# A change to a kernel

A Trainium2 kernel in raw Bass. Each change is traced through the code before it is run; then its result is given, and at the end why.

## The inputs

From the reference program:

~~~python
kernel_name = 'mk_prb_d1_jaxref_r4_42e5b3'
~~~

The reference program's inputs, by name, type and shape:

~~~text
L0_attn_x: float32 [8, 512, 256]
L0_attn_in_proj_w: float32 [512, 256]
L0_attn_in_proj_b: float32 [512]
L0_attn_conv_w: float32 [256, 1, 4]
L0_attn_conv_b: float32 [256]
L0_attn_bc_w: float32 [32, 256]
L0_attn_bc_b: float32 [32]
L0_attn_dt_w: float32 [256, 256]
L0_attn_dt_b: float32 [256]
L0_attn_A_log: float32 [256, 16]
L0_attn_D: float32 [256]
L0_attn_out_w: float32 [256, 256]
L0_attn_out_b: float32 [256]
L0_attn_ln_g: float32 [256]
L0_attn_ln_b: float32 [256]
L0_ffn_rw1: float32 [256, 256]
L0_ffn_rb1: float32 [256]
L0_ffn_rw2: float32 [256, 8]
L0_ffn_rb2: float32 [8]
L0_ffn_we1: float32 [8, 256, 1024]
L0_ffn_be1: float32 [8, 1024]
L0_ffn_we2: float32 [8, 1024, 256]
L0_ffn_be2: float32 [8, 256]
~~~

## The kernel

This version passes the check below. Parts that the changes do not touch are left out, as marked.

~~~python
from contextlib import ExitStack
import concourse.bass as bass
from concourse import mybir
from concourse.alu_op_type import AluOpType as ALU
ACT = mybir.ActivationFunctionType
AX = mybir.AxisListType
F32 = mybir.dt.float32
BF16 = mybir.dt.bfloat16
I32 = mybir.dt.int32
P = 128
B, L, D = 8, 512, 256
KD = D // P
NST, TAPS = 16, 4
E, H, TOPK = 8, 1024, 2
KH = H // P
TOK = B * L
TT = TOK // P
TB = L // P
EPS = 1e-5
MT = TOPK * TOK // P + E - 1
STEPS = 9
assert STEPS * B - 1 == MT
MC = MT + 3
PARTS = 96
BW = H + D
# ... lines 26 to 36 stand in the diff
def build(nc, x, cols, rows, wmix, wroute, brows, we1, we2, consts, constb, out):
    ctx = ExitStack()
    with ctx:
        def sb(name, shape, dt=F32):
            return ctx.enter_context(nc.sbuf_tensor(name, shape, dt))
# ... lines 42 to 51 stand in the diff
        wm = sb("wm", [P, KD, NW])
        col = sb("col", [P, NCOL])
        aneg = col[:, C_AL:C_AL + KD * NST].rearrange("p (k n) -> p k n", k=KD)
        gam = sb("gam", [P, D])
# ... lines 56 to 63 stand in the diff
        wslot = sb("wslot", [P, MC])
        stat = sb("stat", [P, TB, 6])
        mv = sb("mv", [P, TB, 2])
        rstd = sb("rstd", [P, TB])
        ring = sb("ring", [P, RING, KD, L])
        da = sb("da", [P, DECAYS, KD, L])
        xx = sb("xx", [P, 2, KD, L])
# ... lines 71 to 84 stand in the diff
        rt_i = sb("rt_i", [P, TB], I32)
        scrap = sb("scrap", [P, 4])
        rt_t = sb("rt_t", [P, TB])
        RSQ = 12
# ... lines 89 to 110 left out
        def flat(a):
            return a.rearrange("p k l -> p (k l)")
# ... lines 113 to 116 left out
        mv1 = head[:, 6 * TT:8 * TT].rearrange("p (t s) -> p t s", s=2)
# ... lines 118 to 126 stand in the diff
        rv = [gs, dtt]
        wr = th[:, 0:KD * 264].rearrange("p (k n) -> p k n", k=KD)
# ... lines 129 to 146 left out
        s_const_stage2 = sem("s_const_stage2")
# ... lines 148 to 157 left out
        with nc.Block() as block:
# ... lines 159 to 189 left out
                def statistics(n):
                    if n % 2 == 0:
                        dve.wait_ge(s_x[n // 2], 16)
                    for t in range(n * TB, n * TB + TB):
                        dve.bn_stats(stat1[:, t, :], xall[:, t, :]).then_inc(s_stats, 1)
                    dve.wait_ge(s_stats, n * TB + TB)
                    for t in range(n * TB, n * TB + TB):
                        dve.bn_aggr(mv1[:, t, :], stat1[:, t, :]).then_inc(s_meanvar, 1)
                def invert(piece):
                    at = slice(piece * 2 * TB, (piece + 1) * 2 * TB)
                    dve.wait_ge(s_meanvar, (piece + 1) * 2 * TB)
                    rsqrt(dve, rstd1[:, at], mv1[:, at, 1], ti1[:, at], tf1[:, at], s_rsqrt, piece * RSQ)
# ... lines 202 to 267 left out
            def _(act):
# ... lines 269 to 271 left out
                act.dma_start(gam[:, :], rows[0:D].partition_broadcast(P)).then_inc(s_const_rows, 16)
                act.dma_start(rowb, rows[D:2 * D + E].partition_broadcast(P)).then_inc(s_const_rows, 16)
# ... lines 274 to 280 stand in the diff
                        act.wait_ge(s_turned, h * 4 + 2 * q + k + 1)
                        act.activation(xtb[q][:, k, :], psum[f"up{k}"][:, :], ACT.Copy).then_inc(s_xt_copied, 1)
# ... lines 283 to 310 left out
        lg, rank, beats, top0, top1, incl, slot, tmp, nslot = et[:9]
# ... lines 312 to 314 left out
        both = th[:, P:2 * P].bitcast(BF16)
# ... lines 316 to 322 left out
        CH = 8
# ... lines 324 to 332 left out
        s_counts = sem("s_counts")
# ... lines 334 to 340 left out
        s_sum = sem("s_sum")
        s_scanned = sem("s_scanned")
# ... lines 343 to 345 left out
        s_xtok = sem("s_xtok")
        s_fr_ready = sem("s_fr_ready")
        s_fr_read = sem("s_fr_read")
        s_tap0 = sem("s_tap0")
# ... lines 350 to 367 stand in the diff
        s_ln_stats = sem("s_ln_stats")
# ... lines 369 to 381 left out
        CT = KD * (TAPS - 1)
# ... lines 383 to 400 stand in the diff
                    sync.dma_start(xtok[:, :, :], xn_v[b]).then_inc(s_xtok, 16)
# ... lines 402 to 410 left out
                def load_w1(b, i):
                    j, q = b * STEPS + i, i % WBUF
                    e = sync.value_load(te_i[0:1, bass.ds(j, 1)], min_val=0, max_val=E - 1)
                    if positive(b) or i >= WBUF:
# ... lines 415 to 435 stand in the diff
                    pool.wait_ge(s_tables, 2)
                    if j > 0:
                        pool.wait_ge(s_x_turned, j)
                    pool.indirect_dma_start(xg[:, :], None, xn_d[:, :],
                                            bass.IndirectOffsetOnAxis(ap=gid[:, j:j + 1], axis=0)).then_inc(s_gathered, 16)
# ... lines 441 to 447 stand in the diff
                                            bounds_check=TOK - 1, oob_is_err=False,
                                            compute_op=ALU.add).then_inc(s_scattered, 16)
                def add_state(b, i, r):
# ... lines 451 to 453 left out
# ... lines 454 to 460 stand in the diff
                    pool.tensor_tensor(xtok[:, :, :], xtok[:, :, :],
                                       gam[:, :].unsqueeze(1).to_broadcast([P, TB, D]), ALU.mult).then_inc(s_ln_scaled, 1)
# ... lines 463 to 466 left out
                def step(b, i, prev=None, last=False):
# ... lines 468 to 472 left out
                    if not (last and i == STEPS - 1):
# ... lines 474 to 480 stand in the diff
                pool.wait_ge(s_const_rows, 48)
                n = [0]
                def link(ins):
                    n[0] += 1
                    ins.then_inc(s_bias_step, 1)
                    pool.wait_ge(s_bias_step, n[0])
# ... lines 487 to 516 left out
# ... lines 517 to 531 stand in the diff
                pool.wait_ge(s_out_rows, 16 * 2 * B)
            @block.scalar
            def _(act):
# ... lines 535 to 549 left out
                def gate_in(b, m, f):
                    if positive(b) and m == 0:
                        act.wait_ge(s_y_gated, b)
                    act.wait_ge(s_fr_ready, f + 1)
                    act.activation(gs[:, m, :], psum["fr"][:, :], ACT.Silu,
                                   bias=col[:, C_INB + KD + m:C_INB + KD + m + 1]).then_inc(s_fr_read, 1)
                def conv_act(b):
                    act.wait_ge(s_taps, (b + 1) * CT)
# ... lines 558 to 579 stand in the diff
                                   bias=col[:, C_DTB + m:C_DTB + m + 1]).then_inc(s_fr_read, 1)
                def exp_dt(b):
                    act.wait_ge(s_softplus, b * 4 + 2)
                    act.activation(sp[:, :, :], sp[:, :, :], ACT.Exp, scale=-1.0).then_inc(s_softplus, 1)
                def ln_dt(b):
# ... lines 585 to 592 stand in the diff
                    for m in range(KD):
                        act.activation(y[:, m, :], xc[:, m, :], ACT.Copy, scale=col[:, C_D + m:C_D + m + 1]).then_inc(s_y_start, 1)
                def decay(b, i, r):
# ... lines 596 to 627 left out
                def normalise(b):
                    act.wait_ge(s_ln_shift, b + 1)
# ... lines 630 to 669 stand in the diff
# ... lines 670 to 680 left out
# ... lines 681 to 700 stand in the diff
                dve.wait_ge(s_a, 1)
                dve.tensor_scalar(aneg, aneg, -1.0, None, ALU.mult).then_inc(s_a, 1)
                dve.wait_ge(s_pad, 1)
                def tap(b, m, t):
# ... lines 705 to 708 left out
# ... lines 709 to 728 stand in the diff
                    dve.wait_ge(s_softplus, b * 4 + 4)
                    dve.scalar_tensor_tensor(dtt[:, :, :], xsv, 0.0, sp[:, :, :], ALU.max, ALU.add).then_inc(s_dt, 1)
# ... lines 731 to 779 stand in the diff
                    dve.wait_ge(s_a, 2)
                    dve.wait_ge(s_ln_stats, counted)
                    for j in range(TB):
                        dve.bn_aggr(mv[:, j, :], stat[:, j, :]).then_inc(s_ln_meanvar, 1)
                def invert(b, n):
                    if n == 0:
                        dve.wait_ge(s_ln_meanvar, b * TB + TB)
                    rsqrt_part(dve, n, rstd[:, :], mv[:, :, 1], rt_i[:, :], rt_t[:, :], s_ln_rsqrt, b * RSQ)
                def shift(b):
# ... lines 789 to 832 stand in the diff
                    ins.then_inc(s_link, 1)
                    dve.wait_ge(s_link, steps[0])
# ... lines 835 to 863 left out
                dve.tensor_tensor(l01[:, 0:TT], af[:, TT:2 * TT], af[:, 0:TT], ALU.subtract).then_inc(s_diff, 1)
                for m in range(KD):
# ... lines 866 to 872 stand in the diff
                link(dve.tensor_tensor(tmp, cnt.unsqueeze(2).to_broadcast([P, E, TT]),
# ... lines 874 to 876 left out
# ... lines 877 to 883 stand in the diff
                    link(dve.tensor_reduce(slotf[:, k * TT:(k + 1) * TT], tmp.rearrange("p e t -> p t e"), AX.X, ALU.add))
# ... lines 885 to 896 left out
                def one_hot(i, q, first=False):
# ... lines 898 to 908 left out
                    if q == 0:
                        dve.wait_ge(s_tile_onehot, i * 2 + 1)
                        dve.tensor_tensor(ov[q][:, :, 0, :], oa[q],
                                          idv[:, bass.ts(i * 2, CH)].unsqueeze(2).to_broadcast([P, CH, MC]),
                                          ALU.mult).then_inc(s_ids_in[0], 1)
                for q in range(2):
# ... lines 915 to 922 stand in the diff
                big = nslot_big.rearrange("p (c e) -> p c e", e=E)
# ... lines 924 to 930 left out
                dve.tensor_copy(wslot[:, :], psum["up0"][:, MC:2 * MC]).then_inc(s_tables, 1)
# ... lines 932 to 954 stand in the diff
                dve.wait_ge(s_ln_rsqrt, B * RSQ)
# ... lines 956 to 962 left out
            def _(pe):
                def project(at, rows_out, f, src):
                    if positive(f):
                        pe.wait_ge(s_fr_read, f)
                    for k in range(KD):
                        mm = pe.matmul(psum["fr"][0:rows_out, :], wm[:, k, at:at + rows_out], src[:, k, :],
                                       start=(k == 0), stop=(k == KD - 1))
                    mm.then_inc(s_fr_ready, 1)
                def proj_in(b, m, f):
                    if m == 0:
                        pe.wait_ge(s_xnt, b * 16 + 16)
# ... lines 974 to 1011 stand in the diff
                        pe.wait_ge(s_hidden, j * 2 - 1)
                    for k in range(KD):
                        mm = pe.transpose(tr_x[:, k * P:(k + 1) * P], xg[:, k * P:(k + 1) * P], ident[:, :])
                    mm.then_inc(s_x_turned, 1)
                def expert(j):
                    return pe.value_load(te_i[0:1, bass.ds(j, 1)], min_val=0, max_val=E - 1)
# ... lines 1018 to 1034 left out
                def down(j, e, half):
# ... lines 1036 to 1043 left out
                    for k in range(half * KH // 2, (half + 1) * KH // 2):
# ... lines 1045 to 1091 stand in the diff
                def chunk(i, q, first, last):
# ... lines 1093 to 1112 left out
                for h in range(2):
# ... lines 1114 to 1130 stand in the diff
    import ml_dtypes
# ... lines 1132 to 1135 left out
    def by_part(v):
# ... lines 1137 to 1144 stand in the diff
    brows[E, H:BW] = a["attn_out_b"]
    lay = {
        "x": a["attn_x"].reshape(TOK, D),
        "cols": np.concatenate([by_part(a["attn_in_proj_b"]), a["attn_conv_w"].reshape(KD, P, TAPS).transpose(1, 0, 2).reshape(P, -1),
                                by_part(a["attn_conv_b"]), by_part(a["attn_dt_b"]), by_part(a["attn_D"]),
# ... lines 1150 to 1156 stand in the diff
        "we2": a["ffn_we2"],
# ... lines 1158 to 1162 left out
        np.eye(P, dtype=np.float32), one * p, one * np.arange(MC, dtype=np.float32),
# ... lines 1164 to 1169 left out
    for name in _ORDER:
        v = np.ascontiguousarray(lay[name])
        arrays[f"in_{name}"] = v
        args.append(nc.dram_tensor(f"in_{name}", v.shape, mybir.dt.from_np(v.dtype), kind="ExternalInput").ap())
# ... lines 1174 to 1177 left out
~~~

## The check

Each version is built for the chip and then run in the instruction-level simulator with its race detector on. The run must end, and the outputs must be finite and agree with the reference within bounds. A version can fail by a data race, a semaphore race, a deadlock, NaN or inf, wrong values, a read of memory that it has not written, or a refusal by the build. The simulator fills memory that was never written with NaN and refuses most reads of bytes that still belong to an earlier tile.

## Change 1, to the kernel above

~~~diff
--- before.py
+++ after.py
@@ -26,11 +26,12 @@
 WBUF = 3
 RING = 4
 DECAYS = 4
+REPS = 3
 HBUF = 2
-assert NST % RING == 0
 assert STEPS % WBUF == 0
 C_INB, C_CW, C_CB, C_DTB, C_D, C_AL, C_RB1, C_BCB, NCOL = 0, 4, 12, 14, 16, 18, 50, 52, 53
-W_IN, W_BC, W_DT, W_OUT, NW = 0, 512, 608, 864, 1120
+NBC = 2 * NST
+W_IN, W_BC, W_DT, W_OUT, NW = 0, 512, 544, 800, 1056
 K_ID, K_IOTA, K_J, K_128, K_RST, K_TOK, K_PAD, NK = 0, 128, 256, 256 + MC, 288 + MC, 544 + MC, 576 + MC, 577 + MC
 def held(eng, value):
     return value if isinstance(value, int) else eng.to_reg(value)
@@ -42,10 +43,13 @@
         def sem(name):
             return ctx.enter_context(nc.semaphore(name))
         psum = {n: ctx.enter_context(nc.psum_tensor("ps_" + n, [P, 512], F32))
-                for n in ("up0", "up1", "yx", "bb", "bc", "fr")}
+                for n in ("up0", "up1", "yx", "fr")}
+        u = ctx.enter_context(nc.psum_tensor("ps_u", [P, KD, L], F32))
+        psum["before"], psum["totals"] = u[:, 0, :], u[:, 1, :]
         drive = ctx.enter_context(nc.psum_tensor("ps_drive", [P, KD, L], F32))
         psum["tr0"], psum["tr1"] = drive[:, 0, :], drive[:, 1, :]
         xn_d = nc.dram_tensor("xn_scratch", [TOK, D], F32, kind="Internal").ap()
+        bc_d = nc.dram_tensor("bc_scratch", [B * NST, 2 * L], F32, kind="Internal").ap()
         xnt_d = nc.dram_tensor("xnt_scratch", [B * P, KD * L], F32, kind="Internal").ap()
         w1s = sb("w1s", [P, WBUF, KD, H])
         w2 = sb("w2", [P, E, KH, D])
@@ -56,8 +60,7 @@
         ident = sb("ident", [P, P])
         sel = sb("sel", [PARTS, 32], BF16)
         bpart = sb("bpart", [PARTS, BW], BF16)
-        bcpart = sb("bcpart", [PARTS, L], BF16)
-        bcnext = sb("bcnext", [PARTS, L], BF16)
+        bcs = sb("bcs", [NBC, L])
         te_i = sb("te_i", [P, MC], I32)
         gid = sb("gid", [P, MC], I32)
         sid = sb("sid", [P, MC], I32)
@@ -71,14 +74,15 @@
         xnt, xc = xx[:, 0, :, :], xx[:, 1, :, :]
         gd = sb("gd", [P, 2, KD, L])
         gs, dtt = gd[:, 0, :, :], gd[:, 1, :, :]
-        u = sb("u", [P, KD, L])
         xs = sb("xs", [P, KD, L + TAPS - 1])
         sp = sb("sp", [P, KD, L])
         y = sb("y", [P, KD, L])
         xtok = sb("xtok", [P, TB, D])
         xg = sb("xg", [P, D])
         xgt = sb("xgt", [P, KD, P])
-        th = sb("th", [P, H])
+        rep = sb("rep", [P, REPS, 2, L])
+        kbuf = rep[:, 0, :, :].rearrange("p r l -> p (r l)")
+        th = rep[:, 1, :, :].rearrange("p r l -> p (r l)")
         ht = sb("ht", [P, HBUF, KH, P])
         bup = bpart[:, 0:H].rearrange("p (e c) -> p e c", c=P)
         yo = sb("yo", [P, D])
@@ -118,9 +122,9 @@
         rstd1, tf1 = head[:, 8 * TT:9 * TT], head[:, 9 * TT:10 * TT]
         ti1 = head[:, 10 * TT:11 * TT].bitcast(I32)
         rowb = flat(sp[:, :, :])[:, 384:384 + D + E]
-        ks = flat(u[:, :, :])[:, 0:NK - P]
-        tri = flat(u[:, :, :])[:, NK - P:NK - P + P // 2].bitcast(BF16)
-        ones = flat(u[:, :, :])[:, NK - P // 2:NK].bitcast(BF16)
+        ks = kbuf[:, 0:NK - P]
+        tri = kbuf[:, NK - P:NK - P + P // 2].bitcast(BF16)
+        ones = kbuf[:, NK - P // 2:NK].bitcast(BF16)
         spare = w2.rearrange("p e k d -> p (e k d)")[0:PARTS, (E - 1) * KH * D:(E - 1) * KH * D + BW]
         stage0, stage1 = spare[:, 0:H], spare[:, H:BW]
         xtb = [xnt, xc]
@@ -274,7 +278,7 @@
                 act.dma_start(sel[:, :], constb[0:PARTS, 2 * P:2 * P + 32]).then_inc(s_const_rows, 16)
                 act.dma_start(wm[:, :, :], wmix).then_inc(s_wmix, 16)
                 act.dma_start(ks, consts[:, P:NK]).then_inc(s_const_stage2, 16)
-                act.dma_start(flat(u[:, :, :])[:, NK - P:NK].bitcast(BF16), constb[:, 0:2 * P]).then_inc(s_const_stage2, 16)
+                act.dma_start(kbuf[:, NK - P:NK].bitcast(BF16), constb[:, 0:2 * P]).then_inc(s_const_stage2, 16)
                 def copy_xt(h, q):
                     act.wait_ge(s_xt_stored[q], h * 16)
                     for k in range(KD):
@@ -350,18 +354,13 @@
         s_taps = sem("s_taps")
         s_ln_shift = sem("s_ln_shift")
         s_conv = sem("s_conv")
-        s_bc_parts = sem("s_bc_parts")
-        s_bc_full = sem("s_bc_full")
-        s_bc_taken = sem("s_bc_taken")
+        s_bc_stored = sem("s_bc_stored")
+        s_rep = [sem(f"s_rep{q}") for q in range(REPS)]
         s_softplus = sem("s_softplus")
         s_dt = sem("s_dt")
         s_dtx = sem("s_dtx")
         s_y_start = sem("s_y_start")
         s_y_gated = sem("s_y_gated")
-        s_out1_ready = sem("s_out1_ready")
-        s_out1_read = sem("s_out1_read")
-        s_b_spread = sem("s_b_spread")
-        s_c_spread = sem("s_c_spread")
         s_times_b = sem("s_times_b")
         s_decay = sem("s_decay")
         s_times_c = sem("s_times_c")
@@ -383,18 +382,24 @@
         IN = 8
         NU = NST // IN
         xsv = xs[:, :, TAPS - 1:]
-        bcf = sp[0:PARTS, 1, :]
         yx_y, tr_x = psum["yx"][:, 0:D], psum["up0"][:, 0:D]
-        F_G0, F_G1, F_IN0, F_IN1, F_BC, F_DT0, F_DT1, F_OUT = range(5, 13)
-        FS = 8
-        F_OUT_LAST = F_OUT - 5
+        uses = [("in", 0, 0), ("in", 0, 1), ("bc", 0, 0), ("dt", 0, 0), ("dt", 0, 1)]
+        for b in range(B):
+            if b > 0:
+                uses.append(("out", b - 1, 1))
+            uses += [("gate", b, 0), ("gate", b, 1)]
+            if b < B - 1:
+                uses += [("in", b + 1, 0), ("in", b + 1, 1), ("bc", b + 1, 0), ("dt", b + 1, 0), ("dt", b + 1, 1)]
+            uses.append(("out", b, 0))
+        uses.append(("out", B - 1, 1))
+        front = {use: n for n, use in enumerate(uses)}
         def positive(n):
             return not isinstance(n, int) or n > 0
         with nc.Block() as block:
             @block.sync
             def _(sync):
                 def load_xnt(b):
-                    sync.wait_ge(s_fr_ready, b * FS - FS + F_G1 + 1)
+                    sync.wait_ge(s_fr_ready, front["gate", b - 1, 1] + 1)
                     sync.dma_start(xnt, xnt_v[b]).then_inc(s_xnt, 16)
                 def load_xtok(b):
                     sync.wait_ge(s_out_rows, (b + B) * 16)
@@ -415,21 +420,36 @@
                         sync.wait_ge(s_up_ready, j * 2 - 2 * WBUF + 2)
                     sync.dma_start(w1s[:, q, :, :],
                                    we1[bass.ds(e, 1)].rearrange("o (k p) h -> p (o k) h", p=P)).then_inc(s_w1[q], 16)
-                def batch(b, first=False, last=False):
-                    for i in range(WBUF if first else 0, STEPS - 1 if last else STEPS):
-                        load_w1(b, i)
-                        if i == 4 and not last:
-                            load_xnt(b + 1)
-                        if i == 7 and not first:
-                            load_xtok(b)
+                def store_bc(b):
+                    sync.wait_ge(s_fr_read, front["bc", b, 0] + 1)
+                    sync.dma_start(bc_d.rearrange("(b n) (r l) -> b (n r) l", n=NST, r=2)[b], bcs[:, :]).then_inc(s_bc_stored, 16)
+                def load_rep(g):
+                    if g >= REPS:
+                        sync.wait_ge(s_times_c, g - REPS + 1)
+                    sync.wait_ge(s_bc_stored, (g // NST + 1) * 16)
+                    sync.dma_start(rep[:, g % REPS, :, :].rearrange("p r l -> p (r l)"),
+                                   bc_d[g].partition_broadcast(P)).then_inc(s_rep[g % REPS], 16)
+                store_bc(0)
                 sync.wait_ge(s_tables, 2)
+                for g in range(REPS):
+                    load_rep(g)
                 for i in range(WBUF):
                     load_w1(0, i)
                 sync.dma_start(xtok[:, :, :], xn_v[0]).then_inc(s_xtok, 16)
-                batch(0, first=True)
-                for b in range(1, B - 1):
-                    batch(b)
-                batch(B - 1, last=True)
+                for b in range(B):
+                    for i in range(STEPS):
+                        for r in range(NU if i < IN else 0):
+                            g = b * NST + i * NU + r + REPS
+                            if g < B * NST:
+                                load_rep(g)
+                        if b * STEPS + i + WBUF < MT:
+                            load_w1(b + (i + WBUF) // STEPS, (i + WBUF) % STEPS)
+                        if i == 1 and b < B - 1:
+                            load_xnt(b + 1)
+                        if i == 5 and b < B - 1:
+                            store_bc(b + 1)
+                        if i == 7 and b > 0:
+                            load_xtok(b)
             @block.gpsimd
             def _(pool):
                 def gather(j):
@@ -441,7 +461,7 @@
                 def scatter(s, b, i):
                     if s > 0:
                         pool.wait_ge(s_scattered, s * 16)
-                    if i == 4:
+                    if i == 5:
                         pool.wait_ge(s_out_rows, (b + B) * 16)
                     pool.wait_ge(s_weighed, s + 1)
                     pool.indirect_dma_start(out[:, :], bass.IndirectOffsetOnAxis(ap=sid[:, s:s + 1], axis=0), yo[:, :], None,
@@ -454,7 +474,7 @@
                     if positive(g):
                         pool.wait_ge(s_sum, g)
                     pool.wait_ge(s_times_c, g + 1)
-                    pool.tensor_tensor(y[:, :, :], y[:, :, :], ring[:, (i * NU + r) % RING, :, :],
+                    pool.tensor_tensor(y[:, :, :], y[:, :, :], ring[:, g % RING, :, :],
                                        ALU.add).then_inc(s_sum, 1)
                 def finish(b):
                     pool.wait_ge(s_ln_normed, (b + 1) * TB)
@@ -474,7 +494,7 @@
                         scatter(s, b, i)
                     if i < IN and not (last and i == IN - 1):
                         add_state(b, i, 1)
-                    if i == 3 and prev is not None:
+                    if i == 4 and prev is not None:
                         finish(prev)
                         add_out(prev, s + 1, prev + 1)
                 pool.wait_ge(s_bias_in, 48)
@@ -517,15 +537,9 @@
                 pool.wait_ge(s_tables, 2)
                 for j in range(3):
                     gather(j)
-                for i in range(4):
-                    step(0, i)
-                for b in range(0, B - 1):
-                    for i in range(4, STEPS):
-                        step(b, i)
-                    for i in range(4):
-                        step(b + 1, i, prev=b)
-                for i in range(4, STEPS):
-                    step(B - 1, i, last=True)
+                for b in range(B):
+                    for i in range(STEPS):
+                        step(b, i, prev=b - 1 if b > 0 else None, last=b == B - 1)
                 add_out(B - 1, MT, B - 1 + TB)
                 pool.wait_ge(s_gathered, 16 * MT)
                 pool.wait_ge(s_scattered, 16 * MT)
@@ -558,22 +572,18 @@
                     for m in range(KD):
                         act.activation(xc[:, m, :], xc[:, m, :], ACT.Silu).then_inc(s_conv, 1)
                 def bc_in(b, f):
-                    if positive(b):
+                    act.wait_ge(s_fr_ready, f + 1)
+                    if b > 0:
+                        act.wait_ge(s_bc_stored, b * 16)
+                    act.activation(bcs[:, :], psum["fr"][0:NBC, :], ACT.Identity,
+                                   bias=col[0:NBC, C_BCB:C_BCB + 1]).then_inc(s_fr_read, 1)
+                def dt_in(b, m, f):
+                    act.wait_ge(s_fr_ready, f + 1)
+                    if m == 0 and b > 0:
                         act.wait_ge(s_dt, b)
-                    else:
+                    elif m == 0:
                         act.wait_ge(s_link, 1)
                         act.wait_ge(s_bias_step, 3)
-                    act.wait_ge(s_fr_ready, f + 1)
-                    if positive(b):
-                        act.wait_ge(s_bc_taken, b)
-                    act.activation(bcf, psum["fr"][0:PARTS, :], ACT.Identity,
-                                   bias=col[0:PARTS, C_BCB:C_BCB + 1]).then_inc(s_bc_full, 1)
-                    act.activation(bcnext[:, :], psum["fr"][0:PARTS, :], ACT.Identity,
-                                   bias=col[0:PARTS, C_BCB:C_BCB + 1]).then_inc(s_fr_read, 1)
-                def dt_in(b, m, f):
-                    act.wait_ge(s_fr_ready, f + 1)
-                    if m == 1:
-                        act.wait_ge(s_bc_parts, b * 4 + 4)
                     act.activation(sp[:, m, :], psum["fr"][:, :], ACT.Abs,
                                    bias=col[:, C_DTB + m:C_DTB + m + 1]).then_inc(s_softplus, 1)
                     act.activation(xsv[:, m, :], psum["fr"][:, :], ACT.Identity,
@@ -585,8 +595,8 @@
                     act.wait_ge(s_softplus, b * 4 + 3)
                     act.activation(sp[:, :, :], sp[:, :, :], ACT.Ln, bias=1.0).then_inc(s_softplus, 1)
                 def start_sum(b):
-                    if positive(b):
-                        act.wait_ge(s_out1_read, b)
+                    if b > 0:
+                        act.wait_ge(s_fr_ready, front["out", b - 1, 1] + 1)
                     else:
                         act.wait_ge(s_tables, 2)
                     act.wait_ge(s_conv, (b + 1) * KD)
@@ -630,40 +640,40 @@
                     for j in range(TB):
                         act.activation(xtok[:, j, :], xtok[:, j, :], ACT.Identity, scale=rstd[:, j:j + 1],
                                        bias=rt_t[:, j:j + 1]).then_inc(s_ln_normed, 1)
-                def step(b, i, prev=None, last=False):
-                    s, f = b * STEPS + i, b * FS
-                    prepare = not last
+                def step(b, i):
+                    s = b * STEPS + i
+                    prepare = b < B - 1
                     if i < IN:
                         decay(b, i, 0)
                     if i == 8 and prepare:
                         ln_dt(b + 1)
-                    if not (last and i >= STEPS - 2):
+                    if s + 1 < MT:
                         table_of(ACT.Silu)
                         for h in range(2):
                             hidden(s + 1, h)
                     if i in (0, 1):
-                        gate_in(b, i, f + F_G0 + i)
+                        gate_in(b, i, front["gate", b, i])
+                    if i == 0 and b > 0:
+                        start_sum(b)
                     if i in (2, 3) and prepare:
-                        conv_in(b + 1, i - 2, f + F_IN0 + i - 2)
+                        conv_in(b + 1, i - 2, front["in", b + 1, i - 2])
                     if i == 4 and prepare:
                         conv_act(b + 1)
                     if i == 5 and prepare:
-                        bc_in(b + 1, f + F_BC)
+                        bc_in(b + 1, front["bc", b + 1, 0])
                     if i in (6, 7) and prepare:
-                        dt_in(b + 1, i - 6, f + F_DT0 + i - 6)
+                        dt_in(b + 1, i - 6, front["dt", b + 1, i - 6])
                     table_of(ACT.Exp)
                     if i < IN:
                         decay(b, i, 1)
-                    if not (last and i >= STEPS - 3):
+                    if s + 2 < MT:
                         copy_x(s + 2)
-                    if not (last and i == STEPS - 1):
+                    if s < MT:
                         weigh(s)
-                    if i == 2 and prev is not None:
-                        normalise(prev)
+                    if i == 3 and b > 0:
+                        normalise(b - 1)
                     if i == 7 and prepare:
                         exp_dt(b + 1)
-                    if i == 8 and prepare:
-                        start_sum(b + 1)
                 conv_in(0, 0, 0)
                 conv_in(0, 1, 1)
                 act.wait_ge(s_diff, 1)
@@ -681,20 +691,9 @@
                 copy_x(1)
                 table_of(ACT.Exp)
                 act.wait_ge(s_a, 2)
-                for i in range(2):
-                    step(0, i)
-                step(0, 2)
-                for b in range(0, B - 2):
-                    for i in range(3, STEPS):
+                for b in range(B):
+                    for i in range(STEPS):
                         step(b, i)
-                    for i in range(3):
-                        step(b + 1, i, prev=b)
-                for i in range(3, STEPS):
-                    step(B - 2, i)
-                for i in range(3):
-                    step(B - 1, i, prev=B - 2, last=True)
-                for i in range(3, STEPS):
-                    step(B - 1, i, last=True)
             @block.vector
             def _(dve):
                 dve.memset(xs[:, :, 0:TAPS - 1], 0.0).then_inc(s_pad, 1)
@@ -709,20 +708,6 @@
                     w = C_CW + TAPS * m + t
                     dve.scalar_tensor_tensor(xc[:, m, :], xs[:, m, t:t + L], col[:, w:w + 1], xc[:, m, :],
                                              ALU.mult, ALU.add).then_inc(s_taps, 1)
-                def bc_parts(b, f):
-                    dve.wait_ge(s_bc_full, b + 1)
-                    dve.wait_ge(s_fr_read, f + 1)
-                    dve.tensor_tensor(bcf, bcf, bcnext[:, :], ALU.subtract).then_inc(s_bc_parts, 1)
-                    dve.wait_ge(s_bc_parts, b * 4 + 1)
-                    for r in (1, 2):
-                        dve.tensor_copy(bcnext[32 * r:32 * r + 32, :], bcf[32 * r:32 * r + 32, :]).then_inc(s_bc_parts, 1)
-                    dve.wait_ge(s_bc_parts, b * 4 + 3)
-                    dve.tensor_tensor(bcnext[64:96, :], bcf[64:96, :], bcnext[64:96, :], ALU.subtract).then_inc(s_bc_parts, 1)
-                def take_bc(b):
-                    if positive(b):
-                        dve.wait_ge(s_c_spread, b * NST)
-                    dve.wait_ge(s_bc_parts, b * 4 + 4)
-                    dve.tensor_copy(bcpart[:, :], bcnext[:, :]).then_inc(s_bc_taken, 1)
                 def inputs(b):
                     if positive(b):
                         dve.wait_ge(s_decay, b * NST * KD)
@@ -731,49 +716,39 @@
                     dve.wait_ge(s_dt, b + 1)
                     dve.wait_ge(s_conv, (b + 1) * KD)
                     dve.tensor_tensor(u[:, :, :], xc, dtt[:, :, :], ALU.mult).then_inc(s_dtx, 1)
-                def times_b(b, i, r):
-                    g = b * NST + i * NU + r
-                    if i == 0 and r == 0:
-                        dve.wait_ge(s_dtx, b + 1)
-                    dve.wait_ge(s_b_spread, g + 1)
-                    dve.wait_ge(s_scanned, g + DECAYS)
+                def times_b(g):
+                    if g % NST == 0:
+                        dve.wait_ge(s_dtx, g // NST + 1)
+                    dve.wait_ge(s_rep[g % REPS], (g // REPS + 1) * 16)
+                    if g > 0:
+                        dve.wait_ge(s_times_c, g)
                     dve.tensor_tensor(drive[:, :, :], u[:, :, :],
-                                      psum["bb"][:, :].unsqueeze(1).to_broadcast([P, KD, L]),
-                                      ALU.mult).then_inc(s_times_b, 1)
-                def scan(b, i, r):
-                    g = b * NST + i * NU + r
-                    row = ring[:, (i * NU + r) % RING, :, :]
+                                      rep[:, g % REPS, 0:1, :].to_broadcast([P, KD, L]), ALU.mult).then_inc(s_times_b, 1)
+                def scan(g):
                     dve.wait_ge(s_times_b, g + 1)
                     dve.wait_ge(s_decay, g * 2 + 2)
-                    if positive(b) or i * NU + r >= RING:
+                    states = drive[:, :, :].rearrange("p k l -> p (k l)")
+                    dve.tensor_tensor_scan(states, da[:, g % DECAYS, :, :].rearrange("p k l -> p (k l)"), states, 0.0,
+                                           ALU.mult, ALU.add).then_inc(s_scanned, 1)
+                def times_c(g):
+                    dve.wait_ge(s_scanned, g + DECAYS + 1)
+                    if g >= RING:
                         dve.wait_ge(s_sum, g - RING + 1)
-                    dve.tensor_tensor_scan(row.rearrange("p k l -> p (k l)"),
-                                           da[:, g % DECAYS, :, :].rearrange("p k l -> p (k l)"),
-                                           drive[:, :, :].rearrange("p k l -> p (k l)"), 0.0, ALU.mult,
-                                           ALU.add).then_inc(s_scanned, 1)
-                def times_c(b, i, r):
-                    g = b * NST + i * NU + r
-                    row = ring[:, (i * NU + r) % RING, :, :]
-                    dve.wait_ge(s_scanned, g + DECAYS + 1)
-                    dve.wait_ge(s_c_spread, g + 1)
-                    dve.tensor_tensor(row, row, psum["bc"][:, :].unsqueeze(1).to_broadcast([P, KD, L]),
-                                      ALU.mult).then_inc(s_times_c, 1)
+                    dve.tensor_tensor(ring[:, g % RING, :, :], drive[:, :, :],
+                                      rep[:, g % REPS, 1:2, :].to_broadcast([P, KD, L]), ALU.mult).then_inc(s_times_c, 1)
                 def gated(b):
                     dve.wait_ge(s_sum, (b + 1) * NST)
-                    dve.wait_ge(s_fr_read, b * FS + F_G1 + 1)
+                    dve.wait_ge(s_fr_read, front["gate", b, 1] + 1)
                     dve.tensor_tensor(y[:, :, :], y[:, :, :], gs[:, :, :], ALU.mult).then_inc(s_y_gated, 1)
-                def add_xn(b, f):
-                    dve.wait_ge(s_xtok, b * 16 + 16)
-                    dve.wait_ge(s_fr_ready, f + 1)
-                    dve.tensor_tensor(xtok[:, 0:2, :], xtok[:, 0:2, :],
-                                      psum["fr"][:, :].rearrange("p (j d) -> p j d", j=2), ALU.add).then_inc(s_fr_read, 1)
-                    dve.wait_ge(s_out1_ready, b + 1)
-                    dve.tensor_tensor(xtok[:, 2:4, :], xtok[:, 2:4, :],
-                                      psum["bc"][:, :].rearrange("p (j d) -> p j d", j=2), ALU.add).then_inc(s_out1_read, 1)
-                def statistics(b, j, f):
-                    if j == 0:
-                        dve.wait_ge(s_fr_read, f + 1)
-                        dve.wait_ge(s_out1_read, b + 1)
+                def add_xn(b, half):
+                    if half == 0:
+                        dve.wait_ge(s_xtok, b * 16 + 16)
+                    dve.wait_ge(s_fr_ready, front["out", b, half] + 1)
+                    two = xtok[:, 2 * half:2 * half + 2, :]
+                    dve.tensor_tensor(two, two, psum["fr"][:, :].rearrange("p (j d) -> p j d", j=2), ALU.add).then_inc(s_fr_read, 1)
+                def statistics(b, j):
+                    if j % 2 == 0:
+                        dve.wait_ge(s_fr_read, front["out", b, j // 2] + 1)
                     dve.bn_stats(stat[:, j, :], xtok[:, j, :]).then_inc(s_ln_stats, 1)
                 def mean_var(b):
                     counted = held(dve, b * TB + TB)
@@ -789,44 +764,35 @@
                     dve.wait_ge(s_ln_rsqrt, (b + 1) * RSQ)
                     dve.scalar_tensor_tensor(rt_t[:, :], mv[:, :, 0], -1.0, rstd[:, :], ALU.mult,
                                              ALU.mult).then_inc(s_ln_shift, 1)
-                def between(b, i, k, prev, prepare):
-                    f = b * FS
-                    if i == 0 and prev is not None and k in (0, 1, 5, 6):
-                        statistics(prev, (0, 1, 5, 6).index(k), prev * FS + F_OUT)
-                    if i == 0 and prev is not None and k == 7:
-                        mean_var(prev)
-                    if i == 1 and prev is not None:
-                        invert(prev, k)
-                    if i in (2, 3) and prepare and k >= 5:
+                def between(b, i, k):
+                    last = b - 1
+                    if i == 0 and k == 1 and last >= 0:
+                        gated(last)
+                    if i == 0 and k == 7 and last >= 0:
+                        add_xn(last, 0)
+                    if i == 1 and k == 2 and last >= 0:
+                        add_xn(last, 1)
+                    if i == 1 and k in (4, 5, 6, 7) and last >= 0:
+                        statistics(last, k - 4)
+                    if i == 2 and k == 0 and last >= 0:
+                        mean_var(last)
+                    if i == 2 and last >= 0:
+                        for n in range(RSQ // 8 * k + min(k, RSQ % 8), RSQ // 8 * (k + 1) + min(k + 1, RSQ % 8)):
+                            invert(last, n)
+                    if i == 3 and k == 0 and last >= 0:
+                        shift(last)
+                    if i in (2, 3) and k >= 5 and b < B - 1:
                         tap(b + 1, i - 2, k - 4)
-                def step(b, i, prev=None, last=False):
-                    s, f = b * STEPS + i, b * FS
-                    prepare = not last
-                    if i < IN:
-                        times_b(b, i, 0)
-                        between(b, i, 0, prev, prepare)
-                        scan(b, i, 0)
-                        between(b, i, 1, prev, prepare)
-                        times_c(b, i, 0)
-                        for k in (2, 3, 4):
-                            between(b, i, k, prev, prepare)
-                        times_b(b, i, 1)
-                        between(b, i, 5, prev, prepare)
-                        scan(b, i, 1)
-                        between(b, i, 6, prev, prepare)
-                        times_c(b, i, 1)
-                        between(b, i, 7, prev, prepare)
-                    if i == 1 and prev is not None:
-                        for n in range(8, RSQ):
-                            invert(prev, n)
-                        shift(prev)
-                    if i == 5 and prepare:
-                        bc_parts(b + 1, f + F_BC)
-                    if i == 8 and prepare:
-                        take_bc(b + 1)
-                        inputs(b + 1)
-                        gated(b)
-                        add_xn(b, f + F_OUT)
+                def step(b, i):
+                    for r in range(NU):
+                        g = b * NST + i * NU + r
+                        times_b(g)
+                        between(b, i, 4 * r)
+                        scan(g)
+                        between(b, i, 4 * r + 1)
+                        times_c(g)
+                        between(b, i, 4 * r + 2)
+                        between(b, i, 4 * r + 3)
                 steps = [0]
                 def link(ins):
                     steps[0] += 1
@@ -866,7 +832,7 @@
                     for t in range(1, TAPS):
                         tap(0, m, t)
                 dve.wait_ge(s_counts, 2)
-                tot = psum["bc"][:, 0:256]
+                tot = psum["totals"][:, 0:256]
                 link(dve.tensor_tensor_scan(incl.rearrange("p e t -> p (e t)"), k_rst, tot, 0.0, ALU.mult, ALU.add))
                 link(dve.tensor_tensor(slot, incl, tot.rearrange("p (e t) -> p e t", e=E), ALU.subtract))
                 link(dve.tensor_copy(cnt, incl[:, :, TT - 1]))
@@ -877,7 +843,7 @@
                 link(dve.tensor_tensor_scan(sinc, unit, nt, 0.0, ALU.mult, ALU.add))
                 link(dve.tensor_tensor(st, sinc, nt, ALU.subtract))
                 link(dve.tensor_scalar(st128, st, float(P), None, ALU.mult))
-                link(dve.tensor_tensor(slot, slot, psum["bb"][:, 0:256].rearrange("p (e t) -> p e t", e=E), ALU.add))
+                link(dve.tensor_tensor(slot, slot, psum["before"][:, 0:256].rearrange("p (e t) -> p e t", e=E), ALU.add))
                 link(dve.tensor_tensor(slot, slot, st128.unsqueeze(2).to_broadcast([P, E, TT]), ALU.add))
                 for k, top in enumerate((top0, top1)):
                     link(dve.tensor_tensor(tmp, top, slot, ALU.mult))
@@ -915,8 +881,6 @@
                     dve.wait_ge(s_xn_stored[q], 16 * B // 2)
                 one_hot(0, 0, True)
                 one_hot(0, 1, True)
-                bc_parts(0, 2)
-                take_bc(0)
                 for i in range(1, NCH // 2):
                     one_hot(i, 0)
                     one_hot(i, 1)
@@ -932,23 +896,18 @@
                 dve.tensor_scalar(gid[:, :], ids, k_pad, float(TOK - 1), ALU.add, ALU.min).then_inc(s_tables, 1)
                 for r in range(DECAYS):
                     dve.memset(da[:, r, :, 0], 0.0).then_inc(s_scanned, 1)
-                inputs(0)
-                for i in range(2):
-                    step(0, i)
-                for b in range(0, B - 1):
-                    for i in range(2, STEPS):
+                for b in range(B):
+                    inputs(b)
+                    for i in range(IN):
                         step(b, i)
-                    for i in range(2):
-                        step(b + 1, i, prev=b)
-                for i in range(2, STEPS - 1):
-                    step(B - 1, i, last=True)
                 dve.wait_ge(s_times_c, B * NST)
                 dve.wait_ge(s_sum, B * NST - 1)
-                dve.tensor_tensor(y[:, :, :], y[:, :, :], ring[:, RING - 1, :, :], ALU.add).then_inc(s_sum, 1)
+                dve.tensor_tensor(y[:, :, :], y[:, :, :], ring[:, (B * NST - 1) % RING, :, :], ALU.add).then_inc(s_sum, 1)
                 gated(B - 1)
-                add_xn(B - 1, (B - 1) * FS + F_OUT_LAST)
-                for j in range(TB):
-                    statistics(B - 1, j, (B - 1) * FS + F_OUT_LAST)
+                for half in range(2):
+                    add_xn(B - 1, half)
+                    for j in range(2):
+                        statistics(B - 1, 2 * half + j)
                 mean_var(B - 1)
                 for n in range(RSQ):
                     invert(B - 1, n)
@@ -974,38 +933,21 @@
                     project(W_IN + m * P, P, f, xnt)
                 def proj_bc(b, f):
                     pe.wait_ge(s_conv, b * KD + KD)
-                    project(W_BC, PARTS, f, xc)
+                    project(W_BC, NBC, f, xc)
                 def proj_dt(m, f):
                     project(W_DT + m * P, P, f, xc)
-                def proj_out(b, f):
+                def proj_out(b, half):
                     pe.wait_ge(s_y_gated, b + 1)
-                    pe.wait_ge(s_fr_read, f)
-                    for o, (bank, ready) in enumerate((("fr", s_fr_ready), ("bc", s_out1_ready))):
-                        for c in range(2):
-                            j = 2 * o + c
-                            dst = psum[bank][:, c * D:(c + 1) * D]
-                            pe.matmul(dst, sel[:, E:E + 1].to_broadcast([PARTS, P]), bpart[:, H:BW],
-                                      start=True, stop=False)
-                            for k in range(KD):
-                                mm = pe.matmul(dst, y[:, k, j * P:(j + 1) * P], wm[:, k, W_OUT:W_OUT + D],
-                                               start=False, stop=(k == KD - 1))
-                        mm.then_inc(ready, 1)
-                def spread_b(b, i, r):
-                    g, n = b * NST + i * NU + r, i * NU + r
-                    if i == 0 and r == 0:
-                        pe.wait_ge(s_bc_taken, b + 1)
-                    if positive(g):
-                        pe.wait_ge(s_times_b, g)
-                    pe.matmul(psum["bb"][:, :], sel[:, n:n + 1].to_broadcast([PARTS, P]), bcpart[:, :],
-                              start=True, stop=True).then_inc(s_b_spread, 1)
-                def spread_c(b, i, r):
-                    g, n = b * NST + i * NU + r, i * NU + r + NST
-                    if positive(g):
-                        pe.wait_ge(s_times_c, g)
-                        if i == 0 and r == 0:
-                            pe.wait_ge(s_out1_read, b)
-                    pe.matmul(psum["bc"][:, :], sel[:, n:n + 1].to_broadcast([PARTS, P]), bcpart[:, :],
-                              start=True, stop=True).then_inc(s_c_spread, 1)
+                    pe.wait_ge(s_fr_read, front["out", b, half])
+                    for c in range(2):
+                        j = 2 * half + c
+                        dst = psum["fr"][:, c * D:(c + 1) * D]
+                        pe.matmul(dst, sel[:, E:E + 1].to_broadcast([PARTS, P]), bpart[:, H:BW],
+                                  start=True, stop=False)
+                        for k in range(KD):
+                            mm = pe.matmul(dst, y[:, k, j * P:(j + 1) * P], wm[:, k, W_OUT:W_OUT + D],
+                                           start=False, stop=(k == KD - 1))
+                    mm.then_inc(s_fr_ready, 1)
                 def turn_x(j):
                     pe.wait_ge(s_gathered, j * 16 + 16)
                     if positive(j):
@@ -1045,47 +987,40 @@
                         mm = pe.matmul(yx_y, ht[:, j % HBUF, k, :], w2[:, bass.ds(e, 1), k, :], start=False, stop=(k == KH - 1))
                     if half == 1:
                         mm.then_inc(s_down_ready, 1)
-                def step(b, i, e, e_next, last=False):
-                    s, f = b * STEPS + i, b * FS
-                    prepare = not last
-                    first_layer = not (last and i >= STEPS - 2)
-                    second_layer = not (last and i == STEPS - 1)
-                    if i < IN:
-                        spread_b(b, i, 0)
-                    if first_layer:
+                def step(b, i, e, e_next):
+                    s = b * STEPS + i
+                    prepare = b < B - 1
+                    if s + 1 < MT:
                         up(b, i + 1, e_next, 0)
-                    if i < IN:
-                        spread_c(b, i, 0)
-                    if i in (0, 1):
-                        proj_in(b, KD + i, f + F_G0 + i)
+                    if i == 0 and b > 0:
+                        proj_out(b - 1, 1)
+                    if i == 1:
+                        proj_in(b, KD + 1, front["gate", b, 1])
                     if i in (2, 3) and prepare:
-                        proj_in(b + 1, i - 2, f + F_IN0 + i - 2)
+                        proj_in(b + 1, i - 2, front["in", b + 1, i - 2])
+                    if i == 5 and prepare:
+                        proj_bc(b + 1, front["bc", b + 1, 0])
                     if i in (6, 7) and prepare:
-                        proj_dt(i - 6, f + F_DT0 + i - 6)
-                    if first_layer:
+                        proj_dt(i - 6, front["dt", b + 1, i - 6])
+                    if s + 1 < MT:
                         up(b, i + 1, e_next, 1)
-                    e_after = None if last and i >= STEPS - 3 else expert(s + 2)
-                    if i == 5 and prepare:
-                        proj_bc(b + 1, f + F_BC)
-                    if second_layer:
+                    e_after = expert(s + 2) if s + 2 < MT else None
+                    if i == 0:
+                        proj_in(b, KD, front["gate", b, 0])
+                    if s < MT:
                         down(s, e, 0)
-                    if i < IN:
-                        spread_b(b, i, 1)
-                    if second_layer:
-                        if not (last and i >= STEPS - 3):
+                        if s + 2 < MT:
                             turn_x(s + 2)
                         down(s, e, 1)
-                    if i < IN:
-                        spread_c(b, i, 1)
                     if i == 8:
-                        proj_out(b, f + (F_OUT_LAST if last else F_OUT))
+                        proj_out(b, 0)
                     return e_next, e_after
                 pe.wait_ge(s_wmix, 16)
                 proj_in(0, 0, 0)
                 proj_in(0, 1, 1)
                 pe.wait_ge(s_both, 1)
-                pe.matmul(psum["bb"][:, 0:256], tri, both, start=True, stop=True).then_inc(s_counts, 1)
-                pe.matmul(psum["bc"][:, 0:256], ones, both, start=True, stop=True).then_inc(s_counts, 1)
+                pe.matmul(psum["before"][:, 0:256], tri, both, start=True, stop=True).then_inc(s_counts, 1)
+                pe.matmul(psum["totals"][:, 0:256], ones, both, start=True, stop=True).then_inc(s_counts, 1)
                 def place(i, q, a, first, last):
                     return pe.matmul(psum["up0"][:, 0:2 * MC], ob[q][:, a, :],
                                      ov[q][:, a, :, :].rearrange("p v c -> p (v c)"), start=first, stop=last)
@@ -1114,17 +1049,10 @@
                     up(0, 0, e, h)
                 turn_x(1)
                 e_next = expert(1)
-                for i in range(2):
-                    e, e_next = step(0, i, e, e_next)
-                for b in range(0, B - 1):
-                    e, e_next = expert(b * STEPS + 2), expert(b * STEPS + 3)
-                    for i in range(2, STEPS):
+                for b in range(B):
+                    for i in range(STEPS):
                         e, e_next = step(b, i, e, e_next)
-                    for i in range(2):
-                        e, e_next = step(b + 1, i, e, e_next)
-                e, e_next = expert((B - 1) * STEPS + 2), expert((B - 1) * STEPS + 3)
-                for i in range(2, STEPS):
-                    e, e_next = step(B - 1, i, e, e_next, last=True)
+                proj_out(B - 1, 1)
     return nc
 _ORDER = ("x", "cols", "rows", "wmix", "wroute", "brows", "we1", "we2", "consts", "constb")
 def kernel(**inputs):
@@ -1137,8 +1065,9 @@
         return v.reshape(-1, P).T
     def rows_of(w):
         return w.reshape(KD, P, -1).transpose(1, 0, 2)
-    bcb = np.concatenate([a["attn_bc_b"]] * 3 + [np.zeros(P - PARTS, np.float32)])
-    bcw = a["attn_bc_w"].T
+    pairs = np.arange(NBC).reshape(2, NST).T.reshape(-1)
+    bcb = np.concatenate([a["attn_bc_b"][pairs], np.zeros(P - NBC, np.float32)])
+    bcw = a["attn_bc_w"][pairs].T
     brows = np.zeros((32, BW), np.float32)
     brows[0:KH, 0:H] = a["ffn_be1"].reshape(E, KH, P).transpose(1, 0, 2).reshape(KH, H)
     brows[0:E, H:BW] = a["ffn_be2"]
@@ -1150,7 +1079,7 @@
                                 a["attn_A_log"].reshape(KD, P, NST).transpose(1, 0, 2).reshape(P, -1),
                                 by_part(a["ffn_rb1"]), by_part(bcb)], axis=1),
         "rows": np.concatenate([a["attn_ln_g"], a["attn_ln_b"], a["ffn_rb2"]]),
-        "wmix": rows_of(np.concatenate([a["attn_in_proj_w"].T, bcw, bcw, bcw, a["attn_dt_w"].T, a["attn_out_w"].T], axis=1)),
+        "wmix": rows_of(np.concatenate([a["attn_in_proj_w"].T, bcw, a["attn_dt_w"].T, a["attn_out_w"].T], axis=1)),
         "wroute": rows_of(np.concatenate([a["ffn_rw1"], a["ffn_rw2"]], axis=1)),
         "brows": brows,
         "we1": a["ffn_we1"],
~~~

### Trace

1. Hunks in order.
- Constants: REPS=3, NBC=32; the `wm` column offsets shrink.
- PSUM: "bb" and "bc" go; `u` becomes a two-bank tensor, aliased as "before" and "totals".
- New DRAM scratch `bc_d`; SBUF `bcs` replaces `bcpart`/`bcnext`; `rep` is added, and `kbuf` and `th` alias its slots 0 and 1.
- Semaphores: s_bc_parts, s_bc_full, s_bc_taken, s_out1_*, s_b_spread and s_c_spread go; s_bc_stored and s_rep[3] come.
- `front` table: use numbers of bank "fr".
- Sync: store_bc, load_rep, one merged loop.
- Pool: the out-row work moves one step later; ring index is `g % RING`.
- Act: bc_in, dt_in, start_sum and step are rewritten; start_sum moves to i == 0 of its own batch.
- DVE: times_b and times_c use `rep`, and scan works in `drive`; gated and add_xn move into `between` of the next batch.
- PE: the spreads go; proj_out is split in halves, both on "fr".
- Host: B and C columns are interleaved.

2. PSUM space. up0, up1, yx and fr take 4 banks, `u` 2 and `drive` 2, so 8 of 8. Each [P, KD, L] slice is 512 fp32, one bank. It fits.

3. Operands. times_b reads `u` (PSUM) and `rep` (SBUF). The scan reads `da` (SBUF) and `states` (PSUM). times_c reads `drive` and `rep`. The Trainium skill's PSUM page allows a VectorE instruction one tensor input from PSUM, and each has just one. `slot + psum["before"]` and the scan over `tot` also have one.

4. SBUF. Removed per partition: u 4096, th 4096, bcpart and bcnext 2048 bytes. Added: rep 12288, bcs 2048. The growth is 4096 bytes; the total is not formed.

5. Does a rep load overwrite live constants? NK = 577+74 = 651 words, within slot 0's 1024. load_rep(0) follows `sync.wait_ge(s_tables, 2)`, and the second increment sits on the gid instruction, which reads k_pad. The printed readers are finished by then.

6. Layout of B and C. `pairs` is 0,16,1,17,..., so row 2n holds B of state n and row 2n+1 holds C. The view `b (n r) l` stores them so that `bc_d[g]` is B then C. Slot g % 3 waits for (g//3+1)*16: g=0 waits 16, g=3 waits 32 on s_rep[0]. Reload of g=3 waits s_times_c 1, which follows both reads of slot 0. Closed.

7. Reuse of `drive`. times_b(g) waits s_times_c g, so the previous times_c has read it. scan(g) waits s_times_b g+1, and times_c waits s_scanned g+5, where the four memsets account for DECAYS. Ordered.

8. Numbers in `front`. in 0,1; bc 2; dt 3,4; then b=0: gate 5,6; in(1) 7,8; bc(1) 9; dt(1) 10,11; out(0,0) 12. b=1: out(0,1) 13, gate(1,0) 14, gate(1,1) 15. PE issues them in that order: proj_out(0,0) at step(0,8), then proj_out(0,1), gate 0 and gate 1. The numbering agrees.

9. Can PE pass step(0,8)? `proj_out(0, 0)` waits s_y_gated 1. gated(0) runs on DVE in `between(1, 0, 1)`, after scan(16). scan(16) needs s_decay 34, from `decay(1, 0, 0)`, the first item of Act's step(1,0). Act's step(0,8) needs both up halves, turn_x and down, all placed before proj_out(0,0) on PE. Pool's sums up to 16 depend on times_c(15). So gated(0) runs, and PE issues proj_out(0,0), with s_fr_ready reaching 13.

10. Can the second half run? PE's step(1,0) is up half 0, then `proj_out(b - 1, 1)`, whose wait is `pe.wait_ge(s_fr_read, front["out", b, half])`, that is s_fr_read >= 13. Reads of uses 0..11 give 12. The thirteenth increment is add_xn(0, 0) on DVE.

11. Where is add_xn(0,0)? `if i == 0 and k == 7 and last >= 0: add_xn(last, 0)`. In DVE's step(1,0), k=7 is `between(b, i, 4 * r + 3)` with r=1, after times_b(17), scan(17) and times_c(17). scan(17) waits `s_decay, g * 2 + 2` = 36. Decays through state 16 give 34; the last two come from `decay(1, 0, 1)`.

12. Where is decay(1,0,1)? Act's step(1,0) issues decay r=0, hidden for both halves, `gate_in(b, 0, 14)`, `start_sum(b)`, and only then `decay(b, i, 1)`. gate_in waits s_fr_ready 15, which needs proj_out(0,1) and then proj_in for gate 0. start_sum(1) waits `front["out", 0, 1] + 1` = 14, which is proj_out(0,1) itself. Both lie behind the PE instruction of step 10.

13. Is the ring real? PE at proj_out(0,1) waits for DVE's add_xn(0,0); DVE at scan(17) waits for Act's decay(1,0,1); Act at gate_in (or earlier, at hidden of half 1, whose up also follows proj_out(0,1)) waits for PE. The engines take their streams in order, and a wait blocks everything behind it. Could the left-out decay body have produced state 17 already? Batch 1 decays need `dtt` of inputs(1), written after DVE finished batch 0. Only decay(1,0,0) stands between, and scan's two-per-state count together with 16 calls per batch matches one state per call. If that call gave state 17 too, the count of inputs, `b * NST * KD`, would not fit 16 calls. The ring stands, independent of timing.

14. Other places. load_xnt waits for gate(b-1,1)'s projection before overwriting `xnt`. bc_in for b > 0 waits s_bc_stored b*16 before rewriting `bcs`. dt_in waits s_dt b before `sp` and `xsv` are reused. conv_in(b+1) comes after start_sum(b) on Act; completion detail for `xc` rests on left-out lines of conv_in. No earlier failure shows.

15. Weighing. Batch 0 has no `last` work and can finish. In batch 1's first step the three-engine cycle PE → DVE → Act → PE is met on every schedule. The forecast is a deadlock there, with unseen lines of decay the only reservation.

Verdict before the run: it deadlocks (chance of passing: 4 in 100).

### Result

The version deadlocked.

~~~text
DeadlockException: Deadlock detected!
simulate(): machine quiescent with 44 timeline(s) still parked — deadlock:
  core 0 I-2414: parked on SemWait { wait: SyncWait { sync_type: semaphore, id: 164, ant_name: Some("s_y_start"), wait_mode: sem_ge_imm, wait_value: Some(4), wait_reg: None }, receive_overhead_ns: 8 }
  core 0 I-3674: parked on SemWait { wait: SyncWait { sync_type: semaphore, id: 177, ant_name: Some("s_up_ready"), wait_mode: sem_ge_imm, wait_value: Some(22), wait_reg: None }, receive_overhead_ns: 8 }
  core 0 I-5575: parked on SemWait { wait: SyncWait { sync_type: semaphore, id: 167, ant_name: Some("s_decay"), wait_mode: sem_ge_imm, wait_value: Some(36), wait_reg: None }, receive_overhead_ns: 7 }
  core 0 I-8221: parked on SemWait { wait: SyncWait { sync_type: semaphore, id: 152, ant_name: Some("s_fr_read"), wait_mode: sem_ge_imm, wait_value: Some(13), wait_reg: None }, receive_overhead_ns: 29 }
[cut]
~~~

## Trying a fix

Steps 10 to 13 found this ring: `s_fr_read` 13 is PE's wait in `proj_out(0, 1)`, `s_decay` 36 is DVE's in `scan(17)`. A second ring follows: gate use 14 needs `add_xn(0, 1)`, also behind that scan. Both additions must precede state 17.

~~~diff
--- before.py
+++ after.py
@@ -769,7 +769,7 @@
                     if i == 0 and k == 1 and last >= 0:
                         gated(last)
-                    if i == 0 and k == 7 and last >= 0:
+                    if i == 0 and k == 2 and last >= 0:
                         add_xn(last, 0)
-                    if i == 1 and k == 2 and last >= 0:
+                    if i == 0 and k == 3 and last >= 0:
                         add_xn(last, 1)
                     if i == 1 and k in (4, 5, 6, 7) and last >= 0:
~~~

After `gated(0)`, PE can issue `proj_out(0, 0)`; `add_xn(0, 0)` supplies read 13, releasing `proj_out(0, 1)`, and `add_xn(0, 1)` supplies read 14 for the gate. Neither output projection needs state 17, so Act reaches `decay(1, 0, 1)`. Counts and space stay unchanged. The risk is a later fault that the early stop hid, likely the order of `start_sum` and `conv_in` on `xc`, whose waits are left out. Passing is more likely than not. Chance of passing: 76 in 100.

The patched version passed the check.

The pass confirms that the patched order ends and meets the check; it was not run on a chip. The patch cures the fault. It puts `times_b(17)` behind both output projections; `scan(17)` has to wait for them in any case while `decay(b, i, 1)` stays behind `gate_in`. "Both additions must precede state 17" is therefore too strict: with that order on Act they must precede `scan(17)`, and `times_b(17)` closes no ring. Issuing `decay(1, 0, 1)` earlier would not be enough alone: `add_xn(0, 1)` would still stand behind `scan(18)`, which needs `decay(1, 1, 0)`, and that call stands behind the `gate_in` that needs `add_xn(0, 1)`. No run moved either addition alone. The guessed `xc` fault did not appear.

## Why change 1 failed

The rule comes from the code: each stream blocks at its wait, so a read that frees a bank may not stand behind a result that the blocked stream has to allow. A chip would hang too, as the Trainium skill's hang page says of unsatisfiable waits. Before the change, `gated(b)` and `add_xn` stood together in step 8, ahead of every scan of the next batch, and the second output half had bank "bc". PE's wait in `spread_c` (`s_out1_read`) therefore closed no ring.

The trace in hindsight. The forecast was right, by the right ring. Steps 10 to 13 decided it, and they hold. Step 12 named `gate_in` and `start_sum` as the blocked waits; the parked `s_up_ready` 22 fits `hidden(10, 1)`, the earlier stop that step 13 named as the alternative. Step 13 rested on the left-out body of `decay`; the parked 36 settles that one call does not cover state 17. Step 14's doubt about `conv_in` was not settled by the failing run; the patched version passed with those lines as they were. Step 4's growth of 4096 bytes is false: it missed `wm`, whose `NW` falls from 1120 to 1056, which takes off 512 bytes per partition (2 x 64 x 4), so the growth is 3584 bytes. Its total was not formed, though the version was built.

To carry over. When a wait for a buffer, such as a PSUM bank in use, is put in front of work that another engine needs, follow that wait through every engine's program order, and check that the access which releases the buffer does not stand behind a result which that blocked work must allow.
